# Splitting the two block-level Strassen products into two phases, plain products for the first and last V groups, and a new placement of norms, sums and masks in the group loop

A Trainium2 kernel in Tile, reviewed for correctness before it was run.

## The reference

~~~python
import numpy as np
import jax
import jax.numpy as jnp
def _softmax(x, axis=-1):
    return jax.nn.softmax(x, axis=axis)
def _gelu(x):
    return jax.nn.gelu(x, approximate=True)
def _silu(x):
    return jax.nn.silu(x)
def _sigmoid(x):
    return jax.nn.sigmoid(x)
def _layernorm(x, axis=-1, eps=1e-5):
    m = jnp.mean(x, axis=axis, keepdims=True)
    v = jnp.var(x, axis=axis, keepdims=True)
    return (x - m) / jnp.sqrt(v + eps)
def _scatter_add(tgt, idx, src, axis=0):
    return tgt.at[idx].add(src)
def _segment_sum(src, seg, n):
    return jax.ops.segment_sum(src, seg, n)
kernel_name = 'mk_adj_preln_d2_adj_512_cc55c8'
def setup_inputs(seed: int = 0):
    np.random.seed(seed)
    _w = jnp.asarray
    def _rec_inputs():
        import jax
        import jax.numpy as jnp
        _gk = jax.random.key(seed)
        x = -0.001547 + 1.001 * jax.random.normal(jax.random.fold_in(_gk, 1), (128, 128, 512), jnp.float32)
        _w = (1.0 + jnp.arange(128, dtype=jnp.float32)) ** -0.5
        _w = _w / _w.mean()
        _pij = jnp.clip(0.03125 * _w[:, None] * _w[None, :], 0.0, 1.0)
        _a = jax.random.uniform(jax.random.fold_in(_gk, 2), (128, 128)) < _pij
        _a = jnp.logical_or(_a, jnp.swapaxes(_a, -1, -2))
        _a = jnp.logical_or(_a, jnp.eye(128, dtype=bool))
        _af = _a.astype(jnp.float32)
        _af = _af * jax.random.uniform(jax.random.fold_in(_gk, 3), (128, 128), jnp.float32, 0.05, 0.237401)
        adj = _af
        return x, adj
    x, adj = _rec_inputs()
    def _L0_gnn_setup():
        import jax, jax.numpy as jnp
        import numpy as np
        key = jax.random.key(seed)
        k1, k2, k3, k4 = jax.random.split(key, 4)
        B, D, N = (4, 128, 512)
        scale = 1.0 / np.sqrt(2 * D)
        x = jax.random.normal(k1, (B, D, N), dtype=jnp.float32)
        W1 = jax.random.normal(k2, (D, D), dtype=jnp.float32) * scale
        W2 = jax.random.normal(k3, (D, D), dtype=jnp.float32) * scale
        b = jax.random.normal(k4, (D,), dtype=jnp.float32) * scale
        return {'x': x, 'W1': W1, 'W2': W2, 'b': b}
    _L0_gnn_all = _L0_gnn_setup()
    _L0_gnn_in = {k: v for k, v in _L0_gnn_all.items() if k in ('b', )}
    del _L0_gnn_all
    def _L1_gnn_setup():
        import jax, jax.numpy as jnp
        import numpy as np
        B, N, D = (4, 2048, 512)
        H, HD = (8, 64)
        key = jax.random.key(seed)
        ks = jax.random.split(key, 6)
        x = jax.random.normal(ks[0], (B, N, D), dtype=jnp.float32)
        adj = (jax.random.uniform(ks[1], (N, N)) < 0.1).astype(jnp.float32)
        adj = jnp.maximum(adj, jnp.eye(N, dtype=jnp.float32))
        s = 0.02
        Wq = jax.random.normal(ks[2], (D, H * HD), dtype=jnp.float32) * s
        Wk = jax.random.normal(ks[3], (D, H * HD), dtype=jnp.float32) * s
        Wv = jax.random.normal(ks[4], (D, H * HD), dtype=jnp.float32) * s
        bq = jnp.zeros((H * HD,), dtype=jnp.float32)
        bk = jnp.zeros((H * HD,), dtype=jnp.float32)
        bv = jnp.zeros((H * HD,), dtype=jnp.float32)
        return {'x': x, 'adj': adj, 'Wq': Wq, 'bq': bq, 'Wk': Wk, 'bk': bk, 'Wv': Wv, 'bv': bv}
    _L1_gnn_all = _L1_gnn_setup()
    _L1_gnn_in = {k: v for k, v in _L1_gnn_all.items() if k in ('Wq', 'bq', 'Wk', 'bk', 'Wv', 'bv', )}
    del _L1_gnn_all
    return {
        "x": x,
        "adj": adj,
        "L0_gnn_b": _L0_gnn_in["b"],
        "L1_gnn_Wq": _L1_gnn_in["Wq"],
        "L1_gnn_bq": _L1_gnn_in["bq"],
        "L1_gnn_Wk": _L1_gnn_in["Wk"],
        "L1_gnn_bk": _L1_gnn_in["bk"],
        "L1_gnn_Wv": _L1_gnn_in["Wv"],
        "L1_gnn_bv": _L1_gnn_in["bv"],
    }
def reference(x, adj, L0_gnn_b, L1_gnn_Wq, L1_gnn_bq, L1_gnn_Wk, L1_gnn_bk, L1_gnn_Wv, L1_gnn_bv):
    import jax
    import jax.numpy as jnp
    def _L0_gnn_ref(x, W1, W2, b):
        import jax, jax.numpy as jnp
        import numpy as np
        A = jnp.einsum('od,bdn->bon', W1, x)
        C = jnp.einsum('od,bdn->bon', W2, x) + b[None, :, None]
        pre = A[:, :, None, :] + (C - A)[:, :, :, None]
        out = jnp.max(jax.nn.relu(pre), axis=-1)
        return out
    def _L1_gnn_ref(x, adj, Wq, bq, Wk, bk, Wv, bv):
        import jax, jax.numpy as jnp
        import numpy as np
        B, N, D = (4, 2048, 512)
        H, HD = (8, 64)
        b, n, _ = x.shape
        q = (x @ Wq + bq).reshape(b, n, H, HD)
        k = (x @ Wk + bk).reshape(b, n, H, HD)
        v = (x @ Wv + bv).reshape(b, n, H, HD)
        scores = jnp.einsum('bihd,bjhd->bhij', q, k) / jnp.sqrt(jnp.float32(HD))
        mask = jnp.where(adj == 0, jnp.float32(-1000000000.0), jnp.float32(0.0))
        scores = scores + mask[None, None, :, :]
        weights = jax.nn.softmax(scores, axis=-1)
        out = jnp.einsum('bhij,bjhd->bihd', weights, v)
        return out.reshape(b, n, H * HD)
    h = jnp.maximum(_layernorm(x, axis=-1), 0.0)
    x = x + _L0_gnn_ref(h, adj, adj, L0_gnn_b)
    h = jnp.maximum(_layernorm(x, axis=-1), 0.0)
    x = x + _L1_gnn_ref(h, adj, L1_gnn_Wq, L1_gnn_bq, L1_gnn_Wk, L1_gnn_bk, L1_gnn_Wv, L1_gnn_bv)
    return x
~~~

## The kernel before

This version passed the check below.

~~~python
from contextlib import ExitStack
import concourse.bass as bass
import concourse.tile as tile
from concourse import mybir
from concourse.masks import make_identity
from concourse._compat import with_exitstack
F32 = mybir.dt.float32
I32 = mybir.dt.int32
AF = mybir.ActivationFunctionType
ALU = mybir.AluOpType
AX = mybir.AxisListType
PSUM = bass.MemoryType.PSUM
P = 128
G = 4
H, HD = 8, 64
HE = HD + 1
NC = 4
Q = 32
NQ = P // Q
EPS = 1e-5
SUM_LO, SUM_HI = 1e-25, 1e25
def general(ctx, tc, x, b0_sb, bq_sb, bk_sb, bv_sb, W, adj_sb, adjT, ident, mhalf, out):
    nc = tc.nc
    B, D, N = x.shape
    sb = ctx.enter_context(tc.tile_pool(name="gen", bufs=1))
    ps = ctx.enter_context(tc.tile_pool(name="gen_ps", bufs=1, space=PSUM))
    mask = sb.tile([P, D], F32, name="g_mask")
    nc.vector.tensor_scalar(mask, adj_sb, 0.0, -1e9, op0=ALU.is_equal, op1=ALU.mult)
    mask_h = mask.unsqueeze(1).to_broadcast([P, H, D])
    with tc.For_i(0, B) as b:
        xt = sb.tile([P, N], F32, name="g_x")
        nc.sync.dma_start(xt, x[bass.ds(b, 1)].rearrange("b p n -> p (b n)"))
        st = sb.tile([P, 6], F32, name="g_st")
        mv = sb.tile([P, 2], F32, name="g_mv")
        nc.vector.bn_stats(st, xt)
        nc.vector.bn_aggr(mv, st)
        ve = sb.tile([P, 1], F32, name="g_ve")
        nc.vector.tensor_scalar_add(ve, mv[:, 1:2], EPS)
        rstd = sb.tile([P, 1], F32, name="g_rstd")
        nc.gpsimd.tensor_tensor(rstd, ve, mhalf, op=ALU.pow)
        hn = sb.tile([P, N], F32, name="g_hn")
        nc.vector.tensor_scalar(hn, xt, mv[:, 0:1], 0.0, op0=ALU.subtract, op1=ALU.max)
        nc.scalar.activation(hn, hn, AF.Copy, scale=rstd)
        ph = ps.tile([P, NC, D], F32, name="g_ph")
        for c in range(NC):
            nc.tensor.transpose(ph[:, c, :], hn[:, c * P : (c + 1) * P], ident)
        hT = sb.tile([P, NC, D], F32, name="g_hT")
        nc.scalar.copy(hT, ph)
        pa = ps.tile([P, N], F32, name="g_pa")
        nc.tensor.matmul(pa, adjT, hn, start=True, stop=True)
        amax = sb.tile([P, 1], F32, name="g_amax")
        nc.vector.reduce_max(amax, pa, axis=AX.X)
        c_sb = sb.tile([P, 1], F32, name="g_c")
        nc.vector.tensor_scalar(c_sb, amax, b0_sb, 0.0, op0=ALU.add, op1=ALU.max)
        qkT = []
        for name, bias, scale in (("q", bq_sb, HD ** -0.5), ("k", bk_sb, 1.0)):
            t = sb.tile([P, NC, D], F32, name=f"g_{name}T")
            for f in range(NC):
                pp = ps.tile([P, D], F32, name="g_pp")
                for c in range(NC):
                    nc.tensor.matmul(
                        pp, W[name][:, c, f * P : (f + 1) * P], hT[:, c, :],
                        start=(c == 0), stop=(c == NC - 1),
                    )
                nc.vector.tensor_scalar(
                    t[:, f, :], pp, bias[:, f : f + 1], scale, op0=ALU.add, op1=ALU.mult
                )
            qkT.append(t)
        pv = ps.tile([P, N], F32, name="g_pa")
        for c in range(NC):
            nc.tensor.matmul(
                pv, hT[:, c, :], W["v"][:, c, :], start=(c == 0), stop=(c == NC - 1)
            )
        v = sb.tile([P, N], F32, name="g_v")
        nc.vector.tensor_add(v, pv, bv_sb)
        psc = ps.tile([P, 2, NC, D], F32, name="g_psc")
        for f in range(NC):
            for j in range(2):
                r = slice(j * HD, (j + 1) * HD)
                nc.tensor.matmul(
                    psc[:, j, f, :], qkT[0][r, f, :], qkT[1][r, f, :], start=True, stop=True
                )
        w = sb.tile([P, H, D], F32, name="g_w")
        nc.vector.tensor_tensor(
            w, psc.rearrange("p j f d -> p (j f) d"), mask_h, op=ALU.add
        )
        nmax = sb.tile([P, H], F32, name="g_nmax")
        nc.vector.tensor_reduce(nmax, w, axis=AX.X, op=ALU.max, negate=True)
        ssum = sb.tile([P, H], F32, name="g_ssum")
        for h in range(H):
            nc.scalar.activation(
                w[:, h, :], w[:, h, :], AF.Exp, bias=nmax[:, h : h + 1],
                accum_out=ssum[:, h : h + 1],
            )
        rs = sb.tile([P, 2, NC], F32, name="g_rs")
        nc.vector.reciprocal(rs.rearrange("p j f -> p (j f)"), ssum)
        wT = sb.tile([P, H, D], F32, name="g_wT")
        for half in range(2):
            pw = ps.tile([P, NC, D], F32, name="g_ph")
            for f in range(NC):
                nc.tensor.transpose(pw[:, f, :], w[:, half * NC + f, :], ident)
            nc.vector.tensor_copy(wT[:, half * NC : (half + 1) * NC, :], pw)
        pav = ps.tile([P, NC, 2, HD], F32, name="g_pav")
        for j in range(2):
            for f in range(NC):
                h = 2 * f + j
                nc.tensor.matmul(
                    pav[:, f, j, :], wT[:, j * NC + f, :], v[:, h * HD : (h + 1) * HD],
                    start=True, stop=True,
                )
        o = sb.tile([P, NC, 2, HD], F32, name="g_o")
        nc.vector.tensor_tensor(
            o, pav,
            rs.rearrange("p j f -> p f j").unsqueeze(3).to_broadcast([P, NC, 2, HD]),
            op=ALU.mult,
        )
        y = sb.tile([P, N], F32, name="g_y")
        nc.vector.scalar_tensor_tensor(
            y, xt, c_sb, o.rearrange("p f j d -> p (f j d)"), op0=ALU.add, op1=ALU.add
        )
        nc.sync.dma_start(out[bass.ds(b, 1)].rearrange("b p n -> p (b n)"), y)
@with_exitstack
def tile_adj_preln_d2(
    ctx: ExitStack,
    tc: tile.TileContext,
    x: bass.AP,
    adj: bass.AP,
    b0: bass.AP,
    wq: bass.AP,
    bq: bass.AP,
    wk: bass.AP,
    bk: bass.AP,
    wv: bass.AP,
    bv: bass.AP,
    out: bass.AP,
):
    nc = tc.nc
    B, D, N = x.shape
    NG = B // G
    T = G * D
    HT2 = T // 2
    const = ctx.enter_context(tc.tile_pool(name="const", bufs=1))
    adj_sb = const.tile([P, D], F32, name="adj_sb")
    W = {n: const.tile([P, NC, N], F32, name=f"w{n}_sb") for n in "qkv"}
    WS = {n: const.tile([P, 4, 2, N // 2], F32, name=f"s{n}_sb") for n in "qkv"}
    WB = {n: const.tile([P, 2, 4, P], F32, name=f"ss{n}_sb") for n in "qkv"}
    b0_sb = const.tile([P, 1], F32, name="b0_sb")
    bq_sb = const.tile([P, NC], F32, name="bq_sb")
    bk_sb = const.tile([P, NC], F32, name="bk_sb")
    bv_sb = const.tile([P, N], F32, name="bv_sb")
    ident = const.tile([P, P], F32, name="ident")
    mhalf = const.tile([P, 1], F32, name="mhalf")
    adjT = const.tile([P, D], F32, name="adjT")
    live = const.tile([P, D], F32, name="live")
    RS = const.tile([P, B, H], F32, name="RS")
    ones = const.tile([P, 1], F32, name="ones")
    flag = const.tile([1, 1], I32, name="flag")
    V = const.tile([P, G, H, HE], F32, name="v")
    def fast(ctx):
        xpool = ctx.enter_context(tc.tile_pool(name="xpool", bufs=7))
        proj = ctx.enter_context(tc.tile_pool(name="proj", bufs=2))
        one = ctx.enter_context(tc.tile_pool(name="one", bufs=1))
        work = ctx.enter_context(tc.tile_pool(name="work", bufs=4))
        tmp = ctx.enter_context(tc.tile_pool(name="tmp", bufs=2))
        stat = ctx.enter_context(tc.tile_pool(name="stat", bufs=6))
        ps = ctx.enter_context(tc.tile_pool(name="ps", bufs=1, space=PSUM))
        CNT, w_of, O = [], {}, {}
        X, HN, TB, HT, HB, H2, QT, KT, C, AMAX, WA, RSTD, NMR, PR = ({} for _ in range(14))
        def bank(k):
            return ps.tile([P, 512], F32, name=f"bk{k}")
        def x_of(b):
            return X[b // 2][:, b % 2, :]
        def load(p):
            X[p] = xpool.tile([P, 2, N], F32, name="xp")
            nc.sync.dma_start(X[p], x[2 * p : 2 * p + 2].rearrange("b p n -> p b n"))
        def load_w(eng, name, h):
            src = dict(q=wq, k=wk, v=wv)[name]
            eng.dma_start(
                W[name][:, 2 * h : 2 * h + 2, :],
                src[2 * h * P : (2 * h + 2) * P].rearrange("(c p) f -> p c f", p=P),
            )
        nc.vector.memset(mhalf, -0.5)
        nc.scalar.dma_start(adj_sb, adj)
        for p in range(2):
            X[p] = xpool.tile([P, 2, N], F32, name="xp")
        for i in range(G):
            (nc.scalar if i > 0 else nc.sync).dma_start(x_of(i), x[i])
        load_w(nc.sync, "q", 0)
        load_w(nc.sync, "q", 1)
        nc.scalar.activation(live[:, 0:1], mhalf, AF.Copy)
        for name in "kv":
            load_w(nc.sync, name, 0)
            load_w(nc.scalar, name, 1)
        nc.gpsimd.dma_start(b0_sb, b0.rearrange("(p o) -> p o", o=1))
        nc.gpsimd.dma_start(bq_sb, bq.rearrange("(c p) -> p c", p=P), allow_slow_non_contiguous=True)
        nc.gpsimd.dma_start(bk_sb, bk.rearrange("(c p) -> p c", p=P), allow_slow_non_contiguous=True)
        nc.gpsimd.dma_start(bv_sb, bv.rearrange("(o f) -> o f", o=1).to_broadcast([P, N]))
        for p in range(2, 5):
            load(p)
        make_identity(nc, ident)
        nc.gpsimd.memset(ones, 1.0)
        nc.gpsimd.memset(V[:, :, :, HD:HE], 1.0)
        pt = bank(0)
        nc.tensor.transpose(pt[:, :D], adj_sb, ident)
        nc.scalar.copy(adjT, pt[:, :D])
        live_h = live.unsqueeze(1).to_broadcast([P, NC, D])
        def norm(m):
            g, i = divmod(m, G)
            if i == 0:
                HT[g] = proj.tile([P, G, NC, D], F32, name="hT")
                AMAX[g] = stat.tile([P, G], F32, name="amax")
                C[g] = stat.tile([P, G], F32, name="c")
            HN[m] = work.tile([P, N], F32, name="hn", bufs=3)
            st = stat.tile([P, 6], F32, name="st")
            mv = stat.tile([P, 2], F32, name="mv")
            nc.vector.bn_stats(st, x_of(m))
            nc.vector.bn_aggr(mv, st)
            ve = stat.tile([P, 1], F32, name="ve")
            nc.vector.tensor_scalar_add(ve, mv[:, 1:2], EPS)
            rstd = RSTD[m] = stat.tile([P, 1], F32, name="rstd")
            nc.gpsimd.tensor_tensor(rstd, ve, mhalf, op=ALU.pow)
            nmr = NMR[m] = stat.tile([P, 1], F32, name="nmr")
            nc.gpsimd.tensor_scalar(nmr, mv[:, 0:1], rstd, -1.0, op0=ALU.mult, op1=ALU.mult)
        def norm_end(m):
            nc.scalar.activation(HN[m], x_of(m), AF.Relu, scale=RSTD[m], bias=NMR[m])
            if m >= G:
                add_bv(m)
        def add_bv(m):
            x_m = x_of(m)
            nc.gpsimd.tensor_tensor(x_m, x_m, bv_sb, op=ALU.add)
        def blocks(m):
            g, i = divmod(m, G)
            if i % 2 == 0:
                TB[g] = proj.tile([P, NQ, 2, NC, Q], F32, name="tb")
            nc.vector.transpose(
                TB[g][:, :, i % 2], HN[m].rearrange("p (c q n) -> p q c n", c=NC, q=NQ)
            )
        def move(m):
            g, i = divmod(m, G)
            if i % 2 == 1:
                for a in range(NQ):
                    for q in range(NQ):
                        nc.sync.dma_start(
                            HT[g][q * Q : (q + 1) * Q, i - 1 : i + 1, :, a * Q : (a + 1) * Q],
                            TB[g][a * Q : (a + 1) * Q, q],
                        )
        def transposes(m):
            g, i = divmod(m, G)
            ph = bank(3 + i % 2).rearrange("p (c d) -> p c d", c=NC)
            for c in range(NC):
                nc.tensor.transpose(ph[:, c], HN[m][:, c * P : (c + 1) * P], ident)
            nc.scalar.copy(HT[g][:, i], ph)
        def adjacency(m):
            g, i = divmod(m, G)
            pa = bank(7)
            nc.tensor.matmul(pa, adjT, HN[m], start=True, stop=True)
            nc.vector.reduce_max(AMAX[g][:, i : i + 1], pa, axis=AX.X)
            if i == G - 1:
                nc.vector.tensor_scalar(C[g], AMAX[g], b0_sb, 0.0, op0=ALU.add, op1=ALU.max)
        def h_quarters(g):
            t = HT[g]
            hs = proj.tile([P, 4, 2, 2, D], F32, name="hs")
            HB[g] = dict(
                b11=t[:, 0:2, 0:2], b12=t[:, 2:4, 0:2], b21=t[:, 0:2, 2:4], b22=t[:, 2:4, 2:4],
                **{f"t{k + 1}": hs[:, k] for k in range(4)},
            )
        def h_sum(g, k):
            o, a, b = ("t1 b12 b11", "t2 b22 t1", "t3 b22 b12", "t4 b21 t2")[k].split()
            if k == 0:
                h_quarters(g)
            nc.vector.tensor_sub(HB[g][o], HB[g][a], HB[g][b])
        def h_blocks(g, k):
            if k == 0:
                H2[g] = one.tile([P, 2, 4, D], F32, name="h2")
            b, t = HB[g]["t4 b22".split()[k]].rearrange("p t c d -> p c t d"), H2[g][:, k]
            nc.vector.tensor_sub(t[:, 0:2], b[:, :, 1], b[:, 0])
            nc.vector.tensor_sub(t[:, 2], b[:, 1, 1], t[:, 0])
            nc.vector.tensor_sub(t[:, 3], b[:, 1, 0], t[:, 2])
        def weight_blocks(eng, n):
            for k in range(2):
                a = WA[n]["a22 s4".split()[k]].rearrange("p c (o f) -> p o c f", o=2)
                s = WB[n][:, k]
                for o, x, op, y in (
                    (s[:, 0], a[:, 1, 0], ALU.add, a[:, 1, 1]),
                    (s[:, 2], s[:, 0], ALU.subtract, a[:, 0, 0]),
                    (s[:, 1], a[:, 0, 0], ALU.subtract, a[:, 1, 0]),
                    (s[:, 3], a[:, 0, 1], ALU.subtract, s[:, 2]),
                ):
                    eng.tensor_tensor(o, x, y, op=op)
        def weight_sum(eng, n, k):
            if k == 0:
                w = W[n]
                WA[n] = dict(
                    a11=w[:, 0:2, 0:HT2], a21=w[:, 0:2, HT2:N],
                    a12=w[:, 2:4, 0:HT2], a22=w[:, 2:4, HT2:N],
                    **{f"s{j + 1}": WS[n][:, j] for j in range(4)},
                )
            o, a, op, b = ("s1 a21 + a22", "s2 s1 - a11", "s3 a11 - a21", "s4 a12 - s2")[k].split()
            eng.tensor_tensor(
                WA[n][o], WA[n][a], WA[n][b], op=ALU.add if op == "+" else ALU.subtract
            )
        def weight_sums(eng, n):
            for k in range(4):
                weight_sum(eng, n, k)
        class Products:
            def __init__(self, g, n):
                self.g, self.n = g, n
                self.k0 = 3 if n == "q" else 0
                if n == "q":
                    QT[g] = one.tile([P, NC, T], F32, name="qT")
                elif n == "k":
                    KT[g] = one.tile([P, NC, T], F32, name="kT")
            def dst(self, f, t):
                if self.n == "v":
                    return V[:, 2 * t : 2 * t + 2, 4 * f : 4 * f + 4, 0:HD]
                o = (QT if self.n == "q" else KT)[self.g]
                return o[:, 2 * f : 2 * f + 2, t * HT2 : (t + 1) * HT2]
            def view(self, ap):
                return ap.rearrange("p r (h d) -> p r h d", d=HD) if self.n == "v" else ap
            def mm(self, bank, a, b, first=False):
                a, b = WA[self.n][a], HB[self.g][b]
                for r in range(2):
                    for c in range(2):
                        if self.n == "v":
                            lhs, rhs = b[:, r, c], a[:, c]
                        else:
                            lhs, rhs = a[:, c, r * P : (r + 1) * P], b[:, :, c]
                        nc.tensor.matmul(
                            bank[:, r, :], lhs, rhs,
                            start=first and r == 0 and c == 0, stop=r == 1 and c == 1,
                            skip_group_check=True,
                        )
            def bank(self, k):
                return bank(self.k0 + k).rearrange("p (r n) -> p r n", r=2)
            def biased(self, out, bank, f):
                if self.n == "v":
                    nc.scalar.copy(out, self.view(bank))
                    return
                bias = bq_sb if self.n == "q" else bk_sb
                for r in range(2):
                    nc.scalar.activation(
                        out[:, r], bank[:, r], AF.Identity,
                        bias=bias[:, 2 * f + r : 2 * f + r + 1],
                    )
            def add(self, out, bank, more):
                nc.vector.tensor_tensor(out, self.view(bank), self.view(more), op=ALU.add)
            def p1(self):
                self.a = self.bank(0)
                self.mm(self.a, "a11", "b11", True)
                self.u = tmp.tile([P, 2, 2, HT2], F32, name="u")
                if self.n == "v":
                    self.pf = [self.u[:, 0]] * 2
                    nc.scalar.copy(self.pf[0], self.a)
                else:
                    self.pf = [tmp.tile([P, 2, HT2], F32, name="p1a", bufs=1), self.u[:, 0]]
                    for f in range(2):
                        self.biased(self.pf[f], self.a, f)
            def p6(self):
                self.b = self.bank(1)
                self.mm(self.b, "s2", "t2", True)
                nc.vector.tensor_tensor(self.u[:, 1], self.b, self.pf[0], op=ALU.add)
            def p2(self):
                self.mm(self.a, "a12", "b21")
                self.biased(self.dst(0, 0), self.a, 0)
            def p7(self):
                self.mm(self.b, "s3", "t3")
                self.u3 = tmp.tile([P, 2, HT2], F32, name="u3", bufs=1)
                nc.vector.tensor_tensor(self.u3, self.b, self.pf[1], op=ALU.add)
            def p5(self):
                self.c = self.bank(2)
                self.mm(self.c, "s1", "t1", True)
                self.add(self.dst(1, 1), self.c, self.u3)
            def p43(self):
                a = [WA[self.n][k].rearrange("p c (o f) -> p o c f", o=2) for k in ("a22", "s4")]
                b = [HB[self.g][k].rearrange("p t c d -> p c t d") for k in ("t4", "b22")]
                s, t = WB[self.n], H2[self.g]
                scr = bank(6).rearrange("p (m k d) -> p m k d", m=2, k=2)
                def blk(x):
                    if self.n == "v":
                        return x.rearrange("p t (o d) -> p o t d", o=2)
                    return x.rearrange("p o (t d) -> p o t d", t=2)
                def mm(out, w, h, start=False):
                    lhs, rhs = (h, w) if self.n == "v" else (w, h)
                    nc.tensor.matmul(
                        out, lhs, rhs, start=start, stop=True, skip_group_check=True
                    )
                bc = [blk(self.b), blk(self.c)]
                u = self.u.rearrange(
                    "p k t (o d) -> p k o t d" if self.n == "v" else "p k o (t d) -> p k o t d",
                    d=D,
                )
                def m1(k):
                    mm(scr[:, 0, k], a[k][:, 0, 0], b[k][:, 0, 0], start=k == 0)
                def m2(k):
                    mm(bc[k][:, 0, 0], a[k][:, 0, 1], b[k][:, 1, 0])
                def m3(k):
                    mm(bc[k][:, 0, 1], s[:, k, 3], b[k][:, 1, 1])
                def m4(k):
                    mm(bc[k][:, 1, 0], a[k][:, 1, 1], t[:, k, 3])
                def m5(k):
                    mm(scr[:, 1, k], s[:, k, 0], t[:, k, 0])
                def m6(k):
                    mm(scr[:, 0, k], s[:, k, 2], t[:, k, 2])
                def m7(k):
                    mm(scr[:, 0, k], s[:, k, 1], t[:, k, 1])
                def more(to, what):
                    nc.vector.tensor_tensor(to, to, what, op=ALU.add)
                m1(0), m1(1), m5(0), m5(1)
                more(u[:, :, 0, 0], scr[:, 0])
                m2(0), m3(0), m6(0), m6(1)
                more(u[:, :, 0, 1], scr[:, 0])
                m4(0), m2(1), m3(1), m4(1), m7(0), m7(1)
                for o in range(2):
                    more(u[:, :, o, 1], scr[:, 1])
                for t_ in range(2):
                    more(u[:, :, 1, t_], scr[:, 0])
                self.add(self.dst(1, 0), self.b, self.u[:, 0])
                self.add(self.dst(0, 1), self.c, self.u[:, 1])
            def p4(self):
                self.mm(self.b, "a22", "t4")
                self.add(self.dst(1, 0), self.b, self.pf[1])
            def p3(self):
                self.mm(self.c, "s4", "b22")
                self.add(self.dst(0, 1), self.c, self.u[:, 1])
        def plain_q(t, f):
            if t == 0 and f == 0:
                QT[0] = one.tile([P, NC, T], F32, name="qT")
            h = HT[0][:, 2 * t : 2 * t + 2]
            pq = bank(2 * t + f).rearrange("p (r n) -> p r n", r=2)
            for r in range(2):
                for c in range(NC):
                    nc.tensor.matmul(
                        pq[:, r, :], W["q"][:, c, (2 * f + r) * P : (2 * f + r + 1) * P],
                        h[:, :, c], start=r == 0 and c == 0, stop=r == 1 and c == NC - 1,
                        skip_group_check=True,
                    )
            for r in range(2):
                k = 2 * f + r
                nc.scalar.activation(
                    QT[0][:, k, t * HT2 : (t + 1) * HT2], pq[:, r], AF.Identity,
                    bias=bq_sb[:, k : k + 1],
                )
        def spare_tile():
            t = proj.tile([P, NQ, 2, NC, Q], F32, name="tb")
            return t.rearrange("p a i c r -> p (a i c r)")
        def scores(g):
            for i in range(G):
                psc = [bank(2 * i + j).rearrange("p (f d) -> p f d", f=NC) for j in range(2)]
                for f in range(NC):
                    for j in range(2):
                        r = slice(j * HD, (j + 1) * HD)
                        nc.tensor.matmul(
                            psc[j][:, f, :],
                            KT[g][r, f, i * D : (i + 1) * D],
                            QT[g][r, f, i * D : (i + 1) * D],
                            start=True, stop=True,
                        )
                w = w_of[g * G + i] = work.tile([P, 2, NC, D], F32, name="w")
                for j in range(2):
                    nc.scalar.activation(w[:, j], psc[j], AF.Exp, scale=HD ** -0.5)
        def mask(eng, b, j):
            w = w_of[b]
            eng.tensor_tensor(w[:, j], w[:, j], live_h, op=ALU.mult)
        def apply(g, n_last=G):
            o = O[g] = one.tile([P, G, N], F32, name="o")
            parts = []
            for i in range(G):
                b = g * G + i
                w = w_of.pop(b)
                if i % n_last == 0:
                    last = bank(7 if i == 0 else 0)
                main = bank(3 + i)
                for h in range(H):
                    pav, c = (main, h * HE) if h < H - 1 else (last, i % n_last * HE)
                    for k in range(2):
                        r = slice(k * HD, (k + 1) * HD)
                        nc.tensor.matmul(
                            pav[r, c : c + HE], w[:, h % 2, h // 2, r], V[:, i, h, :],
                            start=True, stop=True,
                        )
                parts.append((
                    main[:, 0 : 7 * HE].rearrange("p (h e) -> p h e", e=HE),
                    RS[:, b, 0:7],
                    o[:, i, 0 : 7 * HD].rearrange("p (h d) -> p h d", d=HD),
                ))
                if i % n_last == n_last - 1:
                    i0 = i + 1 - n_last
                    parts.append((
                        last[:, 0 : n_last * HE].rearrange("p (i e) -> p i e", e=HE),
                        RS[:, b + 1 - n_last : b + 1, 7],
                        o[:, i0 : i + 1, 7 * HD : N],
                    ))
            for po, rs, oo in parts:
                nc.vector.reciprocal(rs, po[:, :, HD])
                nc.vector.tensor_tensor(
                    oo, po[:, :, 0:HD],
                    rs.unsqueeze(2).to_broadcast([P, rs.shape[1], HD]), op=ALU.mult,
                )
        def residual(b, eng=nc.vector):
            g, i = divmod(b, G)
            y = O[g][:, i]
            x_b, c_b = x_of(b), C[g][:, i : i + 1]
            if eng is nc.vector:
                eng.scalar_tensor_tensor(y, x_b, c_b, y, op0=ALU.add, op1=ALU.add)
            else:
                nc.scalar.activation(x_b, x_b, AF.Identity, bias=c_b)
                eng.tensor_tensor(y, x_b, y, op=ALU.add)
            nc.sync.dma_start(out[b], y)
        def count(b0, b1):
            r = RS[:, b0:b1].rearrange("p b h -> p (b h)")
            ok = (spare_tile() if b0 == 0 else live)[:, 0 : (b1 - b0) * H]
            cnt = const.tile([P, 1], F32, name=f"cnt{len(CNT)}")
            CNT.append(cnt)
            nc.vector.tensor_single_scalar(ok, r, SUM_LO, op=ALU.is_ge)
            nc.vector.scalar_tensor_tensor(
                ok, r, SUM_HI, ok, op0=ALU.is_le, op1=ALU.mult, accum_out=cnt
            )
        def next_norms(m):
            return {
                1: [(norm, m)], 2: [(norm_end, m)],
                6: [(norm, m + 1)], 7: [(norm_end, m + 1)], 8: [(blocks, m), (adjacency, m)],
                9: [(norm, m + 2)],
                12: [(blocks, m + 1), (move, m + 1), (norm_end, m + 2), (adjacency, m + 1)],
                13: [(norm, m + 3)], 14: [(norm_end, m + 3), (adjacency, m + 2), (blocks, m + 2)],
                15: [(blocks, m + 3), (move, m + 3)], 16: [(adjacency, m + 3)],
            }
        with tc.manual_schedule():
            for m in range(G):
                norm(m)
                norm_end(m)
                if m in (1, 2):
                    transposes(m - 1)
                if m == 2:
                    adjacency(0)
            nc.vector.tensor_single_scalar(live, adjT, 0.0, op=ALU.not_equal)
            transposes(2)
            adjacency(1)
            transposes(3)
            adjacency(2)
            adjacency(3)
            weight_sums(nc.gpsimd, "v")
            plain_q(0, 0)
            plain_q(0, 1)
            weight_sums(nc.vector, "k")
            for k in range(4):
                h_sum(0, k)
            norm(G)
            norm_end(G)
            norm(G + 1)
            norm_end(G + 1)
            plain_q(1, 0)
            blocks(G)
            blocks(G + 1)
            move(G + 1)
            plain_q(1, 1)
            k = Products(0, "k")
            more = {
                0: [(adjacency, G), (norm, G + 2), (norm_end, G + 2)],
                1: [(norm, G + 3), (norm_end, G + 3), (blocks, G + 2)],
                2: [(adjacency, G + 1)], 3: [(blocks, G + 3), (move, G + 3)],
                4: [(adjacency, G + 2)], 5: [(adjacency, G + 3)],
            }
            for s, p in enumerate((k.p1, k.p6, k.p2, k.p7, k.p5, k.p4, k.p3)):
                p()
                for f, m in more.get(s, ()):
                    f(m)
            weight_blocks(nc.gpsimd, "v")
            weight_sums(nc.gpsimd, "q")
            weight_blocks(nc.gpsimd, "q")
            for m in range(G):
                add_bv(m)
            weight_blocks(nc.gpsimd, "k")
            for g in range(NG):
                b = g * G
                if g > 0:
                    apply(g - 1)
                scores(g)
                part = []
                for p in [Products(g, "v")] + [Products(g + 1, n) for n in "qk" if g + 1 < NG]:
                    part += p.p1, p.p6, p.p2, p.p7, p.p5, p.p43
                todo = {s: [] for s in range(len(part))}
                def add(s, *what):
                    todo[s].append(what)
                if g == 0:
                    for k in range(2):
                        h_blocks(0, k)
                if g + 1 < NG:
                    if g > 0:
                        for i in range(G):
                            residual(b - G + i)
                    for k, s in enumerate((0 if g else 3, 2 if g else 3, 3, 7)):
                        add(s, h_sum, g + 1, k)
                    for k, s in enumerate((8, 9)):
                        add(s, h_blocks, g + 1, k)
                    if g + 2 < NG:
                        for s, l in next_norms(b + 2 * G).items():
                            for what in l:
                                add(s, *what)
                    else:
                        add(6, count, 0, b)
                    for k, s in enumerate((9, 10, 11, 12, 13, 14, 15, 16)):
                        add(s, mask, nc.gpsimd, b + k // 2, k % 2)
                    if g + 2 < NG:
                        add(0, load, 2 * g + 5)
                    if g + 3 < NG:
                        add(8, load, 2 * g + 6)
                else:
                    for k, s in enumerate((0, 0, 0, 1, 2, 2, 3, 3)):
                        add(s, mask, nc.vector, b + k // 2, k % 2)
                    for i, s in enumerate((0, 1, 2, 5)):
                        add(s, residual, b - G + i)
                for s, p in enumerate(part):
                    p()
                    for f, *args in todo[s]:
                        f(*args)
            g = NG - 1
            apply(g, 2)
            count(B - 2 * G, B)
            for i in range(G):
                residual(g * G + i, nc.gpsimd if i < 2 else nc.vector)
            pc = bank(1)
            for k in range(2):
                nc.tensor.matmul(pc[0:1, 0:1], CNT[k], ones, start=k == 0, stop=k == 1)
            nc.scalar.copy(flag, pc[0:1, 0:1])
    with ExitStack() as c:
        fast(c)
    n_ok = nc.values_load(flag[0:1, 0:1])
    with tc.If(n_ok != B * D * H):
        with ExitStack() as c:
            general(c, tc, x, b0_sb, bq_sb, bk_sb, bv_sb, W, adj_sb, adjT, ident, mhalf, out)
_INS = [
    "x", "adj", "L0_gnn_b", "L1_gnn_Wq", "L1_gnn_bq", "L1_gnn_Wk", "L1_gnn_bk",
    "L1_gnn_Wv", "L1_gnn_bv",
]
_OUTS = [((128, 128, 512), "float32")]
def kernel(**inputs):
    import numpy as _np
    import concourse.bacc as _bacc
    import concourse.tile as _tile
    from concourse import mybir as _mybir
    from concourse.bass_utils import run_bass_kernel_spmd as _run
    nc = _bacc.Bacc("TRN2", target_bir_lowering=False, num_devices=1)
    arrays, args = {}, []
    for name in _INS:
        a = _np.ascontiguousarray(inputs[name])
        arrays[f"in_{name}_dram"] = a
        args.append(nc.dram_tensor(f"in_{name}_dram", a.shape, _mybir.dt.from_np(a.dtype), kind="ExternalInput").ap())
    for i, (shape, dtype) in enumerate(_OUTS):
        dt = _mybir.dt.from_np(_np.dtype(dtype))
        args.append(nc.dram_tensor(f"out_{i}_dram", shape, dt, kind="ExternalOutput").ap())
    with _tile.TileContext(nc) as tc:
        tile_adj_preln_d2(tc, *args)
    r = _run(nc, [arrays], core_ids=[0])
    got = tuple(r.results[0][f"out_{i}_dram"] for i in range(len(_OUTS)))
    return got[0]
~~~

## The change

The nested block products that finish each projection are split. `p43a` issues the first scratch-bank products right after `p7`, so their evacuation overlaps `p5`, and `p43b` does the rest. The V projections of the first and last groups use the plain `p4` and `p3`, so `h_blocks(0, ...)` is no longer needed before the loop. Norms, block transposes, adjacency products, h sums and masks move to steps where their engines should have room, with each group's last adjacency product carried into the next trip.

~~~diff
--- before.py
+++ after.py
@@ -271,9 +271,10 @@
             nc.vector.tensor_sub(HB[g][o], HB[g][a], HB[g][b])
         def h_blocks(g, k):
             if k == 0:
                 H2[g] = one.tile([P, 2, 4, D], F32, name="h2")
-            b, t = HB[g]["t4 b22".split()[k]].rearrange("p t c d -> p c t d"), H2[g][:, k]
+            b = HB[g]["b22 t4".split()[k]].rearrange("p t c d -> p c t d")
+            t = H2[g][:, 1 - k]
             nc.vector.tensor_sub(t[:, 0:2], b[:, :, 1], b[:, 0])
             nc.vector.tensor_sub(t[:, 2], b[:, 1, 1], t[:, 0])
             nc.vector.tensor_sub(t[:, 3], b[:, 1, 0], t[:, 2])
         def weight_blocks(eng, n):
@@ -365,56 +366,56 @@
             def p7(self):
                 self.mm(self.b, "s3", "t3")
                 self.u3 = tmp.tile([P, 2, HT2], F32, name="u3", bufs=1)
                 nc.vector.tensor_tensor(self.u3, self.b, self.pf[1], op=ALU.add)
+            def block_views(self):
+                self.wa = [
+                    WA[self.n][k].rearrange("p c (o f) -> p o c f", o=2) for k in ("a22", "s4")
+                ]
+                self.hb = [
+                    HB[self.g][k].rearrange("p t c d -> p c t d") for k in ("t4", "b22")
+                ]
+                self.scr = bank(6).rearrange("p (m k d) -> p m k d", m=2, k=2)
+                o_t = "(o d) -> p {} o t d" if self.n == "v" else "(t d) -> p {} o t d"
+                r = "t" if self.n == "v" else "o"
+                self.ub = self.u.rearrange(f"p k {r} " + o_t.format("k"), d=D)
+                self.bk = lambda x: x.rearrange(f"p {r} " + o_t.format(""), d=D)
+            def block_mm(self, out, w, h, start=False):
+                lhs, rhs = (h, w) if self.n == "v" else (w, h)
+                nc.tensor.matmul(out, lhs, rhs, start=start, stop=True, skip_group_check=True)
+            def more(self, to, what):
+                nc.vector.tensor_tensor(to, to, what, op=ALU.add)
+            def p43a(self):
+                self.block_views()
+                s, t = WB[self.n], H2[self.g]
+                for k in range(2):
+                    self.block_mm(
+                        self.scr[:, 0, k], self.wa[k][:, 0, 0], self.hb[k][:, 0, 0], start=k == 0
+                    )
+                for k in range(2):
+                    self.block_mm(self.scr[:, 1, k], s[:, k, 0], t[:, k, 0])
+                self.more(self.ub[:, :, 0, 0], self.scr[:, 0])
             def p5(self):
                 self.c = self.bank(2)
                 self.mm(self.c, "s1", "t1", True)
                 self.add(self.dst(1, 1), self.c, self.u3)
-            def p43(self):
-                a = [WA[self.n][k].rearrange("p c (o f) -> p o c f", o=2) for k in ("a22", "s4")]
-                b = [HB[self.g][k].rearrange("p t c d -> p c t d") for k in ("t4", "b22")]
-                s, t = WB[self.n], H2[self.g]
-                scr = bank(6).rearrange("p (m k d) -> p m k d", m=2, k=2)
-                def blk(x):
-                    if self.n == "v":
-                        return x.rearrange("p t (o d) -> p o t d", o=2)
-                    return x.rearrange("p o (t d) -> p o t d", t=2)
-                def mm(out, w, h, start=False):
-                    lhs, rhs = (h, w) if self.n == "v" else (w, h)
-                    nc.tensor.matmul(
-                        out, lhs, rhs, start=start, stop=True, skip_group_check=True
-                    )
-                bc = [blk(self.b), blk(self.c)]
-                u = self.u.rearrange(
-                    "p k t (o d) -> p k o t d" if self.n == "v" else "p k o (t d) -> p k o t d",
-                    d=D,
-                )
-                def m1(k):
-                    mm(scr[:, 0, k], a[k][:, 0, 0], b[k][:, 0, 0], start=k == 0)
-                def m2(k):
-                    mm(bc[k][:, 0, 0], a[k][:, 0, 1], b[k][:, 1, 0])
-                def m3(k):
-                    mm(bc[k][:, 0, 1], s[:, k, 3], b[k][:, 1, 1])
-                def m4(k):
-                    mm(bc[k][:, 1, 0], a[k][:, 1, 1], t[:, k, 3])
-                def m5(k):
-                    mm(scr[:, 1, k], s[:, k, 0], t[:, k, 0])
-                def m6(k):
-                    mm(scr[:, 0, k], s[:, k, 2], t[:, k, 2])
-                def m7(k):
-                    mm(scr[:, 0, k], s[:, k, 1], t[:, k, 1])
-                def more(to, what):
-                    nc.vector.tensor_tensor(to, to, what, op=ALU.add)
-                m1(0), m1(1), m5(0), m5(1)
-                more(u[:, :, 0, 0], scr[:, 0])
-                m2(0), m3(0), m6(0), m6(1)
-                more(u[:, :, 0, 1], scr[:, 0])
-                m4(0), m2(1), m3(1), m4(1), m7(0), m7(1)
+            def p43b(self):
+                s, t, u, scr = WB[self.n], H2[self.g], self.ub, self.scr
+                bc = [self.bk(self.b), self.bk(self.c)]
+                for k in range(2):
+                    self.block_mm(scr[:, 0, k], s[:, k, 2], t[:, k, 2])
+                self.more(u[:, :, 0, 1], scr[:, 0])
                 for o in range(2):
-                    more(u[:, :, o, 1], scr[:, 1])
-                for t_ in range(2):
-                    more(u[:, :, 1, t_], scr[:, 0])
+                    self.more(u[:, :, o, 1], scr[:, 1])
+                for k in range(2):
+                    a, b = self.wa[k], self.hb[k]
+                    self.block_mm(bc[k][:, 0, 0], a[:, 0, 1], b[:, 1, 0])
+                    self.block_mm(bc[k][:, 0, 1], s[:, k, 3], b[:, 1, 1])
+                    self.block_mm(bc[k][:, 1, 0], a[:, 1, 1], t[:, k, 3])
+                for k in range(2):
+                    self.block_mm(scr[:, 0, k], s[:, k, 1], t[:, k, 1])
+                for i in range(2):
+                    self.more(u[:, :, 1, i], scr[:, 0])
                 self.add(self.dst(1, 0), self.b, self.u[:, 0])
                 self.add(self.dst(0, 1), self.c, self.u[:, 1])
             def p4(self):
                 self.mm(self.b, "a22", "t4")
@@ -516,14 +517,14 @@
                 ok, r, SUM_HI, ok, op0=ALU.is_le, op1=ALU.mult, accum_out=cnt
             )
         def next_norms(m):
             return {
-                1: [(norm, m)], 2: [(norm_end, m)],
-                6: [(norm, m + 1)], 7: [(norm_end, m + 1)], 8: [(blocks, m), (adjacency, m)],
-                9: [(norm, m + 2)],
-                12: [(blocks, m + 1), (move, m + 1), (norm_end, m + 2), (adjacency, m + 1)],
-                13: [(norm, m + 3)], 14: [(norm_end, m + 3), (adjacency, m + 2), (blocks, m + 2)],
-                15: [(blocks, m + 3), (move, m + 3)], 16: [(adjacency, m + 3)],
+                0: [(norm, m + 1), (norm_end, m + 1)], 3: [(blocks, m)],
+                8: [(adjacency, m)], 9: [(blocks, m + 1), (move, m + 1)],
+                12: [(norm, m + 2), (norm_end, m + 2), (adjacency, m + 1)],
+                13: [(norm, m + 3), (norm_end, m + 3)],
+                14: [(blocks, m + 2), (adjacency, m + 2)],
+                15: [(blocks, m + 3), (move, m + 3)],
             }
         with tc.manual_schedule():
             for m in range(G):
                 norm(m)
@@ -576,30 +577,37 @@
                     apply(g - 1)
                 scores(g)
                 part = []
                 for p in [Products(g, "v")] + [Products(g + 1, n) for n in "qk" if g + 1 < NG]:
-                    part += p.p1, p.p6, p.p2, p.p7, p.p5, p.p43
+                    part += [[p.p1], [p.p6], [p.p2]]
+                    if p.n == "v" and g in (0, NG - 1):
+                        part += [[p.p7], [p.p5], [p.p4, p.p3]]
+                    else:
+                        part += [[p.p7, p.p43a], [p.p5], [p.p43b]]
                 todo = {s: [] for s in range(len(part))}
                 def add(s, *what):
                     todo[s].append(what)
-                if g == 0:
-                    for k in range(2):
-                        h_blocks(0, k)
+                m = b + 2 * G
                 if g + 1 < NG:
                     if g > 0:
                         for i in range(G):
                             residual(b - G + i)
-                    for k, s in enumerate((0 if g else 3, 2 if g else 3, 3, 7)):
-                        add(s, h_sum, g + 1, k)
-                    for k, s in enumerate((8, 9)):
+                    if m < B:
+                        norm(m)
+                        norm_end(m)
+                    if 0 < g < NG - 1:
+                        add(0, adjacency, m - 1)
+                    for k, s in enumerate((1, 2, 2, 3)):
+                        add(s if g > 0 else 3, h_sum, g + 1, k)
+                    for k, s in enumerate((6, 8)):
                         add(s, h_blocks, g + 1, k)
                     if g + 2 < NG:
-                        for s, l in next_norms(b + 2 * G).items():
+                        for s, l in next_norms(m).items():
                             for what in l:
                                 add(s, *what)
                     else:
                         add(6, count, 0, b)
-                    for k, s in enumerate((9, 10, 11, 12, 13, 14, 15, 16)):
+                    for k, s in enumerate((9, 10, 10, 11, 11, 14, 15, 16)):
                         add(s, mask, nc.gpsimd, b + k // 2, k % 2)
                     if g + 2 < NG:
                         add(0, load, 2 * g + 5)
                     if g + 3 < NG:
@@ -608,10 +616,11 @@
                     for k, s in enumerate((0, 0, 0, 1, 2, 2, 3, 3)):
                         add(s, mask, nc.vector, b + k // 2, k % 2)
                     for i, s in enumerate((0, 1, 2, 5)):
                         add(s, residual, b - G + i)
-                for s, p in enumerate(part):
-                    p()
+                for s, ps_ in enumerate(part):
+                    for p in ps_:
+                        p()
                     for f, *args in todo[s]:
                         f(*args)
             g = NG - 1
             apply(g, 2)
~~~

## The check

The check is the build for the chip, then a run in the instruction-level simulator with its race detector on. The run must end, and the outputs must be finite and agree with the reference within bounds. The ways it can end:

A. it passes
B. a data race: two accesses to the same memory (SBUF, PSUM or DRAM) that nothing orders, a PSUM bank conflict among them
C. a semaphore race: a wait that different increments can meet, or an increment or clear that is not ordered with a wait and can change what the wait sees
D. deadlock or hang: instructions wait on each other for ever, whether the build finds the cycle, the simulator stops, or the run times out
E. NaN or inf turns up in an output or on the way
F. wrong values: finite, but they differ from the reference by more than the check allows
G. a read of memory that was never written or still holds another tile's data, or an access out of bounds
H. the build refuses the kernel: no space, an operand or instruction that the hardware rules do not allow, or a check of the builder such as low-precision accumulation
I. the chip stops the program with an error

## The review, before the run

**Scratch bank 6, now live across `p5`.** `p43a` takes `bank(6)`. Its first matmul has `start=k == 0`, which clears the written-bits of the bank. The second product and both `scr[:, 1, k]` products then overwrite.
- In `p43b` the M6 and M7 products add to `scr[:, 0]`.
- Between the two run only `p5` (bank 2 or 5) and todo items, where `adjacency` uses bank 7 and the rest use no PSUM. Scores and `apply` take bank 6 only outside the parts.
- Tile orders the Vector reads of `scr` against the later PE writes, since they are accesses to one tile.

**Algebra.** After `p43b`, u00 has gained M1, u01 M1+M6+M5, u10 M1+M6+M7 and u11 M5+M1+M6+M7. Banks b and c gain M2, M3 and M4. These are the former sums; only the order differs.

**Early update of `u`.** `p43a` changes `u[:, :, 0, 0]` before `p5`.
- `pf[1]` aliases `u[:, 0]`, but its last plain reader is `p7`, which runs earlier in the same step. `p5` reads only `u3`.
- On the `p4`/`p3` path nothing modifies `u`, so `self.pf[1]` is still P1 and `u[:, 1]` is P1+P6.

**`h2`, one slot.** In trip g, V reads H2[g] at steps 3 and 5. `h_blocks(g+1, 0)` first writes the next tile at step 6 and the t4 half comes at step 8. q's `p43a` is at step 9.
- The swap is consistent: `"b22 t4"` pairs with `H2[g][:, 1 - k]`, so index 0 is still t4, matching a22.
- V of groups 0 and 31 never reads H2, so dropping `h_blocks(0, ...)` leaves no unwritten read.

**`hn`, three slots.** Each first write follows the last reader of the tile three back.
- HN[m] (top of trip) follows HN[m-3], last read at step 12 of the previous trip.
- HN[m+1] (step 0) follows HN[m-2], last read at step 14.
- HN[m+2] (step 12) follows HN[m-1], read by the carried adjacency at step 0.
- HN[m+3] (step 13) follows HN[m], read at steps 3 and 8.
- In trip 0 the predecessors are HN[5], HN[6] and HN[7], all consumed before the loop.

No slot wait points forward in program order.

**Carried adjacency.** `add(0, adjacency, m - 1)` covers batch 11 in trip 1 through batch 127 in trip 30. Batch 7 was done before the loop, so each batch is done once. C[g+2] is ready in trip g+1 and read in trip g+3, or after the loop for the last group.

**`hT` and `hs`, two slots each.** `move(m + 1)` at step 9 writes HT[g+2] into HT[g]'s slot, last read by V at step 5. `h_sum(g+1, 0)` writes into hs[g-1], last read in trip g-1. The sums still run in order t1, t2, t3, t4, all by step 3, before q starts at step 6.

**`tb`, two slots.** Pairs are written at steps 3/9 and 14/15, and each is moved out before its slot comes round. `count(0, b)` borrows one in trip 30, when no blocks are pending.

**x loads.** `norm(m)` and `norm(m+1)` need pair 2g+4, loaded in the previous trip at step 8 or preloaded for g=0. `norm(m+2)` needs pair 2g+5, loaded at step 0. Seven slots suffice because residuals run before step 0.

**Masks.** They still run after `scores(g)` and before `apply(g)`. The new step indices stay within 18 steps.

**Shapes and names.** `p4` and `p3` for V go through the generic `mm` and `view`, giving [P,2,4,64] on all operands. `self.more` and `self.bk` shadow nothing in use.

**Least trusted place.** In `block_views`, `o_t.format("")` yields `"p t (o d) -> p  o t d"` with two spaces. A parser that splits on single spaces would refuse it, whereas splitting on whitespace accepts it. The axes themselves resolve: 256 = 2·128 from `d=D`.

Chances: A 92%, B 1%, C 0.5%, D 2%, E 0.5%, F 1.5%, G 0.5%, H 1.5%, I 0.5%.

Forecast: A

## The result

The version passed the check. It also gave the right result on a Trainium2 chip.

## An earlier try

An earlier version of this change read memory that it had not written, or went out of bounds:

~~~text
RuntimeError: Attempt to read data for sbuf tensor h2_640 (id: 123) accessed memory that's uninitialized
~~~

From that version to this one:

~~~diff
--- before.py
+++ after.py
@@ -272,7 +272,8 @@
         def h_blocks(g, k):
             if k == 0:
                 H2[g] = one.tile([P, 2, 4, D], F32, name="h2")
-            b, t = HB[g]["t4 b22".split()[k]].rearrange("p t c d -> p c t d"), H2[g][:, k]
+            b = HB[g]["b22 t4".split()[k]].rearrange("p t c d -> p c t d")
+            t = H2[g][:, 1 - k]
             nc.vector.tensor_sub(t[:, 0:2], b[:, :, 1], b[:, 0])
             nc.vector.tensor_sub(t[:, 2], b[:, 1, 1], t[:, 0])
             nc.vector.tensor_sub(t[:, 3], b[:, 1, 0], t[:, 2])
@@ -518,11 +519,11 @@
         def next_norms(m):
             return {
                 0: [(norm, m + 1), (norm_end, m + 1)], 3: [(blocks, m)],
-                6: [(blocks, m + 1), (move, m + 1)], 8: [(adjacency, m)],
+                8: [(adjacency, m)], 9: [(blocks, m + 1), (move, m + 1)],
                 12: [(norm, m + 2), (norm_end, m + 2), (adjacency, m + 1)],
                 13: [(norm, m + 3), (norm_end, m + 3)],
-                14: [(blocks, m + 2), (blocks, m + 3), (move, m + 3)],
-                15: [(adjacency, m + 2)],
+                14: [(blocks, m + 2), (adjacency, m + 2)],
+                15: [(blocks, m + 3), (move, m + 3)],
             }
         with tc.manual_schedule():
             for m in range(G):
@@ -595,9 +596,9 @@
                         norm_end(m)
                     if 0 < g < NG - 1:
                         add(0, adjacency, m - 1)
-                    for k, s in enumerate((1, 2, 2, 7)):
-                        add(s if g > 0 or k == 3 else 3, h_sum, g + 1, k)
-                    for k, s in enumerate((8, 9)):
+                    for k, s in enumerate((1, 2, 2, 3)):
+                        add(s if g > 0 else 3, h_sum, g + 1, k)
+                    for k, s in enumerate((6, 8)):
                         add(s, h_blocks, g + 1, k)
                     if g + 2 < NG:
                         for s, l in next_norms(m).items():
@@ -605,7 +606,7 @@
                                 add(s, *what)
                     else:
                         add(6, count, 0, b)
-                    for k, s in enumerate((9, 10, 11, 12, 13, 14, 15, 16)):
+                    for k, s in enumerate((9, 10, 10, 11, 11, 14, 15, 16)):
                         add(s, mask, nc.gpsimd, b + k // 2, k % 2)
                     if g + 2 < NG:
                         add(0, load, 2 * g + 5)
~~~

## Which parts matter

Each of these was run through the same check:

- the change without its part at lines 275 to 275 (from `b, t = HB[g]["t4 b22".split()[k]].rearrange("p t c d -> p c t d"), H2[`) of the kernel before: passed the check
- the change without its part at lines 520 to 525 (from `1: [(norm, m)], 2: [(norm_end, m)],`) of the kernel before: passed the check

## Why

**The step counts around `h2` carry the change.** Each step runs its part first: `for p in ps_:` comes before `for f, *args in todo[s]:`. In a trip with g + 1 < NG, V takes steps 0 to 5 and q takes 6 to 11. The pair `[p.p7, p.p43a]` of q is therefore step 9, where the old `p43` stood at step 11.

`p43a` reads both halves of `h2`, through `self.block_mm(self.scr[:, 1, k], s[:, k, 0], t[:, k, 0])` with k = 0 and 1. The earlier try kept the old steps `enumerate((8, 9))`, and at step 9 the second `h_blocks` call is a todo item, after `p43a`. In trip 0 the tile H2[1] is the first `h2`, since V of group 0 takes `p4` and `p3`. Its half 1 was still unwritten when q read it. The simulator said so: "sbuf tensor h2_640 (id: 123) accessed memory that's uninitialized".

This version uses `enumerate((6, 8))`, so both halves are written before step 9. The margin is one step on each side:
- The first write at step 6 follows V's `p43b` at step 5, the last reader of the one-slot tile of the group before.
- The last write at step 8 precedes step 9.

The t4 half also needs the fourth `h_sum`, which now runs at step 3 instead of 7.

**What the part runs decide.** Without the swap in `h_blocks` the kernel still passes. The t4 sum is ready by step 3, so either order of halves is complete by step 8. With the old `next_norms` table it also passes. Neither part by itself is what mends the earlier try; by the code, that is the move of `h_blocks`, which in turn needs either the swap or the earlier fourth `h_sum`, since otherwise the t4 half would be built at step 6 from a sum made at step 7 (the move alone was not run).

The second run must be read with care. With the old table, `norm_end(m)` runs at the top of the trip and again at step 2, so `add_bv(m)` runs twice on one batch. The inputs set `bv` to zeros, so a doubled add cannot show. In the passing version each batch from G onward gets one `norm_end`.

**`hn`, three slots for four batches a trip.** HN[m+2] at step 12 takes the slot of HN[m-1], whose last reader from trip 1 on is the carried `add(0, adjacency, m - 1)`.

**Bank 6.** The only `start` is on the first product of `p43a`. It clears the bits, and the other three products overwrite clear columns. Until `p43b`, the code uses bank 2 or 5 in `p5`; no `adjacency` stands at the steps between, and it uses bank 7. The M6 and M7 products then add to `scr[:, 0]`, as before. A second `start` on the M6 products would have dropped M1 (not run).

**`u` changed before `p5`.** `p43a` adds into `self.u`, which `self.pf[1]` aliases. `p7`, the last plain reader, stands earlier in the same step, and `p5` reads only `self.u3`. Placing `p43a` before `p7` would have put M1 into `u3` (not run).

**Not settled.** The carried adjacency, the mask steps and the plain `p4`/`p3` choice were not left out separately. No run shown uses a nonzero `bv`, `bq` or `bk`. Nothing shown tells whether the new order is faster.

## On a chip

The version also gave the right result on a Trainium2 chip, so for these inputs little is left open. The Trainium skill's PSUM page says that a mistake in the accumulation flags gives wrong numbers and no error on the chip, so the bank 6 sequence rests on the comparison with the reference. That `bq`, `bk` and `bv` are zero is in the reference code and limits the chip run just as it limits the simulator.

## The review in hindsight

The forecast of A was right. The deciding step was the `h2` paragraph: first write at step 6, "the t4 half comes at step 8. q's `p43a` is at step 9". Those are the numbers on which the earlier try failed, with the second write at step 9. The `hn` table, which placed each reuse after its last reader, also holds against the code.

Two small flaws remain. The review gave "least trusted place" to the double space in `block_views`, a matter of parsing, while the one-step margin of `h2` was the fragile place. It also did not say that todo items run after the part of the same step, although this is why a last write at step 9 comes too late for `p43a` at step 9. Its remark that the swap is consistent is true, but the run without that part shows the swap is not needed once the fourth sum stands at step 3.

## What to carry to other kernels

When a stage is split and its first half moves earlier, recount every operand of that half against the step that now reads it; here producers at steps 8 and 9 served a reader at step 11 and failed a reader at step 9. Settle whether work listed under a step runs before or after that step's main part, since a tie decides between written and unwritten. For a one-slot tile count both sides: the first write after the last old reader, the last write before the first new reader. A passing run says nothing about a repeated addition of an input that is all zeros.
